# A change to a kernel

A Trainium2 kernel in raw Bass. Each change is traced through the code before it is run; then its result is given, and at the end why.

## The inputs

From the reference program:

~~~python
kernel_name = 'mk_audio_tower_d1_tok_audfeat512_r4_019199'
~~~

The reference program's inputs, by name, type and shape:

~~~text
x: float32 [128, 125, 128]
L0_tok_Wf: float32 [128, 128]
L0_tok_bf: float32 [128]
L0_tok_Wi: float32 [128, 128]
L0_tok_bi: float32 [128]
L0_tok_Wh: float32 [128, 128]
L0_tok_bh: float32 [128]
L0_attn_mask: bool [512, 512]
L0_attn_padding_mask: bool [4, 512]
L0_attn_wq: float32 [128, 128]
L0_attn_bq: float32 [128]
L0_attn_wk: float32 [128, 128]
L0_attn_bk: float32 [128]
L0_attn_wv: float32 [128, 128]
L0_attn_bv: float32 [128]
L0_attn_wg: float32 [128, 128]
L0_attn_bg: float32 [128]
L0_attn_wo: float32 [128, 128]
L0_attn_bo: float32 [128]
L0_attn_fc1_w: float32 [512, 128]
L0_attn_fc1_b: float32 [512]
L0_attn_fc2_w: float32 [128, 512]
L0_attn_fc2_b: float32 [128]
L0_attn_ln_ffn_g: float32 [512]
L0_attn_ln_ffn_b: float32 [512]
L0_attn_n0_g: float32 [128]
L0_attn_n0_b: float32 [128]
L0_attn_n1_g: float32 [128]
L0_attn_n1_b: float32 [128]
L0_ffn_router_w: float32 [64, 128]
L0_ffn_bias: float32 [64]
L0_ffn_shared_w_gate: float32 [2, 64, 128]
L0_ffn_shared_w_up: float32 [2, 64, 128]
L0_ffn_shared_w_down: float32 [2, 128, 64]
L0_ffn_w_gate: float32 [64, 64, 128]
L0_ffn_w_up: float32 [64, 64, 128]
L0_ffn_w_down: float32 [64, 128, 64]
~~~

## The kernel

This version passes the check below. Parts that the changes do not touch are left out, as marked.

~~~python
import concourse.bass as bass
from concourse import mybir
from contextlib import ExitStack
SEQS, T_IN, D = 128, 125, 128
T = T_IN + 1
GS = 4
GROUPS = SEQS // GS
N = GS * T
HEADS, KD = 8, 16
FC = 4
E, F = 64, 64
PAIRS = E // 2 + 1
# ... lines 13 to 36 stand in the diff
    fp32, f32r = mybir.dt.float32, mybir.dt.float32r
    bf16, fp16 = mybir.dt.bfloat16, mybir.dt.float16
# ... lines 39 to 41 left out
    with ctx:
# ... lines 43 to 46 left out
        def sem(name):
            return ctx.enter_context(nc.semaphore(name))
        whi = sb("whi", [128, 3, PAIRS * 128], f32r)
        wlo = sb("wlo", [128, 3, PAIRS * 128], f32r)
# ... lines 51 to 61 left out
        dmt = sb("dmt", [T, HEADS, T])
        dsum = sb("dsum", [T, HEADS])
        bdm = sb("bdm", [D, D])
        hm = sb("hm", [D, HEADS])
        keepm = sb("keepm", [D, N])
        before = sb("before", [T, T], bf16)
        all1 = sb("all1", [T, T], bf16)
        ones = sb("ones", [T, 1])
        mhalf = sb("mhalf", [T, GS * HEADS])
# ... lines 71 to 77 left out
        col = {n: cols[:, i:i + 1] for i, n in enumerate(
            ["bf", "bi", "bh", "bq", "bg", "bo", "n0_g", "n0_b", "n1_g", "n1_b", "fc2_b"])}
# ... lines 80 to 84 left out
        h0 = sb("h0", [D, N])
        bds = sb("bds", [D, GS * HEADS])
        a_small = sb("a_small", [T, 6, GS * HEADS])
# ... lines 88 to 90 left out
        b_sq = sb("b_sq", [D, 2, N])
        b_x1 = sb("b_x1", [D, N])
        b_mix = sb("b_mix", [D, N])
        hb = sb("hb", [D, N])
# ... lines 95 to 100 left out
        xh = sb("xh", [D, 2, N], f32r)
        xl = sb("xl", [D, 2, N], f32r)
        h1 = sb("h1", [D, 2, N])
# ... lines 104 to 111 left out
        FA = [bank("FA0"), bank("FA1")]
        FB = bank("FB")
        consts_in = sem("consts_in")
        stage_in = [sem(f"stage_in{i}") for i in range(FC)]
        setup_act, setup_dve, setup_pool, setup_pe = sem("setup_act"), sem("setup_dve"), sem("setup_pool"), sem("setup_pe")
        x_in, out_done = sem("x_in"), sem("out_done")
        a_pe, a_act, a_dve, a_pool = sem("a_pe"), sem("a_act"), sem("a_dve"), sem("a_pool")
        b_pe, b_act, b_dve, b_pool = sem("b_pe"), sem("b_act"), sem("b_dve"), sem("b_pool")
        gate_done, up_done, spread_done, down_done = sem("gate_done"), sem("up_done"), sem("spread_done"), sem("down_done")
        silu_done, prod_done, h_done = sem("silu_done"), sem("prod_done"), sem("h_done")
        hh_done, hl_done, out_ready = sem("hh_done"), sem("hl_done"), sem("out_ready")
        block = ctx.enter_context(nc.Block())
        def seqs(t, lo=0):
            return t.rearrange("p (s t) -> p s t", t=T)[:, :, lo:T]
        tile = [ar[:, i, 0:N] for i in range(8)]
        zv = [FA[0][:, 0:GS * T_IN], FA[1][:, 0:GS * T_IN]]
        zs = [v.rearrange("p (s t) -> p s t", t=T_IN) for v in zv]
        body = lambda t: seqs(t, 1)
# ... lines 130 to 132 left out
        osq = ar[0:T, 1, :]
        heads = lambda t: t.rearrange("p (g k) -> p g k", k=KD)
        over_heads = lambda t: t.unsqueeze(2).to_broadcast([T, GS * HEADS, KD])
# ... lines 136 to 141 left out
        router_out = FB[0:T, 0:GS * E].rearrange("p (s e) -> p s e", e=E)
        chunks = [(k, c, min(512, PAIRS * 128 - c)) for k in range(3) for c in range(0, PAIRS * 128, 512)]
        const_loads = [
# ... lines 145 to 152 left out
            (cols[:, 6:7], w["n0_g"]), (cols[:, 7:8], w["n0_b"]), (cols[:, 8:9], w["n1_g"]), (cols[:, 9:10], w["n1_b"]),
            (cols[:, 10:11], w["fc2_b"]), (wfc1[:, :], w["fc1"]), (wfc2[:, :, :], w["fc2"]), (bfc1[:, :], w["fc1_b"]),
            (lng[:, :], w["lng"]), (lnb[:, :], w["lnb"]), (jmat[:, :], w["jmat"]), (wrt[:, :], w["router"]),
            (brt[:, :], w["rbias"].to_broadcast([T, E])), (before[:, :], w["before"]), (all1[:, :], w["all1"]),
            (pick[:, :], w["pick"]),
# ... lines 158 to 173 stand in the diff
            return g * SHARED
        @block.sync
        def _(sp):
# ... lines 177 to 179 left out
            for n, (k, c, width) in enumerate(chunks):
                if n >= FC:
                    sp.wait_ge(setup_act, n - FC + 1)
                    sp.wait_ge(setup_pool, n - FC + 1)
                sp.dma_start(ff[:, n % FC, 0:width], w["experts"][:, k, c:c + width]).then_inc(stage_in[n % FC], 16)
# ... lines 185 to 204 stand in the diff
            mm = nc.tensor.matmul
            def one_pass(outp, lhs, rhs, start=True, stop=True):
# ... lines 207 to 209 left out
            def variance(dst, sq, n, start=True, stop=True):
                for s in range(GS):
                    last = mm(dst[0:T, s:s + 1], sq[:, s * T:(s + 1) * T], nth[:, n:n + 1], start=start and s == 0,
                              stop=stop and s == GS - 1, skip_group_check=True)
                return last
            def spread(dst, rs):
                for s in range(GS):
                    last = mm(dst[:, s * T:(s + 1) * T], rs[:, s:s + 1].to_broadcast([T, 128]), ident[:, :],
                              start=True, stop=True, is_transpose=True)
                return last
            def stage_a(p, a):
                if p == 0:
                    pe.wait_ge(x_in, 16 * (a + 1))
                    if from_group(a, 1):
# ... lines 224 to 260 stand in the diff
                           start=s == 0, stop=False, skip_group_check=True)
                    for h in range(HEADS):
                        mm(FA[0][0:T, :].rearrange("p (s c) -> p s c", c=D)[:, :, h * KD:(h + 1) * KD], dmt[:, h, :],
                           kv[:, :, D + h * KD:D + (h + 1) * KD], start=False, stop=h == HEADS - 1, skip_group_check=True)
                    for s in range(GS):
# ... lines 266 to 277 stand in the diff
                if p == 0:
                    pe.wait_ge(a_dve, did(A_DVE, "r", b))
                    if from_group(b, 1):
# ... lines 281 to 293 stand in the diff
                        mm(FB[:, 0:N], wfc1[:, j * D:(j + 1) * D], b_x1[:, :], start=True, stop=True).then_inc(b_pe, 1)
                if p == 11:
                    pe.wait_ge(b_dve, did(B_DVE, "hs2", b))
                    mm(FB[:, 0:N], jmat[:, :], b_mix[:, :], start=True, stop=True).then_inc(b_pe, 1)
                if p == 13:
                    pe.wait_ge(b_act, did(B_ACT, "fsq1", b))
                    pe.wait_ge(b_dve, did(B_DVE, "c_3", b))
                    variance(FB, b_sq[:, 0, :], 1, start=True, stop=False)
                    variance(FB, b_sq[:, 1, :], 1, start=False, stop=False).then_inc(b_pe, 1)
                if p == 14:
# ... lines 304 to 341 stand in the diff
                        for earlier in range(s):
                            last = mm(FB[0:T, s * E:(s + 1) * E], all1[:, :], mask[:, earlier, :], start=first, stop=False,
                                      skip_group_check=True)
                            first = False
                        if s < GS:
                            last = mm(FB[0:T, s * E:(s + 1) * E], before[:, :], mask[:, s, :], start=first, stop=False,
# ... lines 348 to 354 stand in the diff
                    last.then_inc(b_pe, 1)
            def product(dst, kind, p, hi, lo, start, stop):
                cs = slice(p * 128, (p + 1) * 128)
# ... lines 358 to 360 left out
            def down(p, g, n, buf):
                pe.wait_ge(hl_done, n + 1)
# ... lines 363 to 373 stand in the diff
                            pe.wait_ge(b_pool, did(B_POOL, "xl", g))
                        if from_group(g, 1) or p >= 2:
                            pe.wait_ge(silu_done, n - 1)
                        product(PG[b2], 0, p, xh[:, par, :], xl[:, par, :], True, True).then_inc(gate_done, 1)
                        if p >= 1:
                            pe.wait_ge(prod_done, routed_before(g) + p)
                        elif from_group(g, 1):
                            pe.wait_ge(h_done, n)
                        product(PU, 1, p, xh[:, par, :], xl[:, par, :], True, True).then_inc(up_done, 1)
                        if p != SHARED:
                            if p == 0:
                                pe.wait_ge(b_dve, did(B_DVE, "gt_lo", g))
                            if from_group(g, 1) or p >= 1:
                                pe.wait_ge(h_done, n)
                            mm(PB[:, 0:N], pick[:, p * 128:(p + 1) * 128], gt[:, :], start=True, stop=True)\
                                .then_inc(spread_done, 1)
                        if p >= LAG:
# ... lines 391 to 400 stand in the diff
                last = mm(FB[:, 0:1], wfc2[:, j, :], lnb[:, j:j + 1], start=j == 0, stop=j == FC - 1)
# ... lines 402 to 405 left out
            pipeline(pe, one)
            for p in range(PAIRS - LAG, PAIRS):
                n = (GROUPS - 1) * PAIRS + p
                down(p, GROUPS - 1, n, n % 2)
# ... lines 410 to 485 stand in the diff
                act.wait_ge(h_done, n + 1)
# ... lines 487 to 497 stand in the diff
                        if p == 1 and from_group(g, 1):
                            act.wait_ge(h_done, n - 1)
# ... lines 500 to 511 stand in the diff
            act.wait_ge(consts_in, CONSTS)
            act.wait_ge(setup_dve, 7)
            pipeline(act, one)
            n = GROUPS * PAIRS - 1
            split_h(n, n % 2, True)
        @block.gpsimd
        def _(pool):
# ... lines 519 to 544 stand in the diff
                        if from_group(g, 1) or p >= 2:
# ... lines 546 to 555 stand in the diff
                                   whi[:, k, c:c + width].bitcast(fp32), ALU.subtract).then_inc(setup_pool, 1)
            pool.wait_ge(setup_dve, 7)
            pipeline(pool, one)
        @block.vector
        def _(dve):
            tt, ts, stt = dve.tensor_tensor, dve.tensor_scalar, dve.scalar_tensor_tensor
            add, sub, mul = ALU.add, ALU.subtract, ALU.mult
            def stage_a(p, a):
# ... lines 564 to 662 stand in the diff
                    after("den1")
                    stt(a_small[:, 3, :], a_small[:, 3, :], -1.0, a_small[:, 3, :], mul, ALU.max).then_inc(a_dve, 1)
                    after("den2")
# ... lines 666 to 682 stand in the diff
                    stt(r_t[:, :], FA[1][:, 0:N], col["bo"], tile[2], add, add).then_inc(a_dve, 1)
            def stage_b(p, b, par):
                def after(step):
                    dve.wait_ge(b_dve, did(B_DVE, step, b))
                def var_eps(i, pe_step, eps):
                    dve.wait_ge(b_pe, did(B_PE, pe_step, b))
# ... lines 689 to 700 stand in the diff
                    tt(b_mix[:, :], b_mix[:, :], ff_tile[2], add).then_inc(b_dve, 1)
                    after("hs1")
                    tt(b_mix[:, :], b_mix[:, :], ff_tile[3], add).then_inc(b_dve, 1)
                if p in (11, 12):
                    dve.wait_ge(b_pe, did(B_PE, "mean", b))
                    for j in (2 * (p - 11), 2 * (p - 11) + 1):
# ... lines 707 to 732 stand in the diff
                    dve.memset(carrier[:, 0:1], 0.0)
                    for s in range(GS):
                        last = dve.max(top[:, s, :], lg[:, s, 0:E])
# ... lines 736 to 742 stand in the diff
                        last = dve.match_replace(matched[:, s, :], top[:, s, :], lg[:, s, :], -BIG)
                    last.then_inc(b_dve, 1)
# ... lines 745 to 757 stand in the diff
                    after("keep")
                    tt(nrun[:, :], nrun[:, :], FB[0:T, GS * E:(GS + 1) * E], sub).then_inc(b_dve, 1)
# ... lines 760 to 764 left out
                    after("gk")
# ... lines 766 to 772 stand in the diff
                    dve.tensor_copy(gt[:, :], FB[:, 0:N]).then_inc(b_dve, 1)
                    after("gt_hi")
                    tt(gt[E:2 * E, :], FB[E:2 * E, 0:N], gt[E:2 * E, :], sub).then_inc(b_dve, 1)
# ... lines 776 to 786 stand in the diff
                        dve.wait_ge(up_done, n + 1)
                        if p != SHARED:
                            if from_group(g, 1) or p >= 1:
                                dve.wait_ge(h_done, n)
                            tt(t_t[:, :], s_t[:, b2, :], PU[:, 0:N], mul).then_inc(prod_done, 1)
                            dve.wait_ge(prod_done, routed_before(g) + p + 1)
                            dve.wait_ge(spread_done, routed_before(g) + p + 1)
                            if from_group(g, 1) or p >= 2:
                                dve.wait_ge(hl_done, n - 1)
                            tt(h_t[:, b2, :], t_t[:, :], PB[:, 0:N], mul).then_inc(h_done, 1)
                        else:
                            dve.wait_ge(hl_done, n - 1)
# ... lines 799 to 808 stand in the diff
            dve.memset(h0[:, :], 0.5).then_inc(setup_dve, 4)
# ... lines 810 to 819 left out
            tt(cb[:, :], FB[:, 0:1], col["fc2_b"], add).then_inc(setup_dve, 1)
            dve.wait_ge(setup_dve, SETUP_DVE + 1)
            pipeline(dve, one)
            finish(GROUPS - 1, (GROUPS - 1) % 2)
def kernel(**inputs):
# ... lines 825 to 833 left out
    experts = np.empty((128, 3, PAIRS * 128), f32)
    for kind, (routed, shared) in enumerate((("w_gate", "shared_w_gate"), ("w_up", "shared_w_up"))):
# ... lines 836 to 842 left out
    decay = np.log(f32(1) - f32(2) ** (f32(-5) - np.arange(HEADS, dtype=f32))).astype(f32)
    dm = np.where(diff[None] >= 0, np.exp(diff[None] * decay[:, None, None]), 0).astype(f32)
# ... lines 845 to 850 left out
    arrays = {
# ... lines 852 to 860 left out
        "n1_g": column(i["L0_attn_n1_g"]), "n1_b": column(i["L0_attn_n1_b"]),
# ... lines 862 to 869 left out
        "hm": np.where(head[:, None] == np.arange(HEADS)[None, :], scale, 0).astype(f32),
# ... lines 871 to 881 left out
~~~

## The check

Each version is built for the chip and then run in the instruction-level simulator with its race detector on. The run must end, and the outputs must be finite and agree with the reference within bounds. A version can fail by a data race, a semaphore race, a deadlock, NaN or inf, wrong values, a read of memory that it has not written, or a refusal by the build. The simulator fills memory that was never written with NaN and refuses most reads of bytes that still belong to an earlier tile.

## Change 1, to the kernel above

~~~diff
--- before.py
+++ after.py
@@ -13,24 +13,27 @@
 SHARED = PAIRS - 1
 TOP_K = 6
 CAPACITY = SEQS * T * TOP_K * 2 // E
+SHIFT = 10
 LAG = 2
 BIG = 3.0e38
 A_PE = ["zf_zi", "zh", "center", "var", "spread", "kv", "qg", "outer", "mix", "turn", "wo"]
-A_ACT = ["zf", "zi", "zh", "abs", "exps", "c", "sq", "q", "g", "osq"]
+A_ACT = ["zf", "zi", "zh", "abs", "exps", "sq", "c", "q", "g", "osq"]
 A_DVE = ["mf", "mi", "mh", "n2", "d", "e", "m", "nd", "rd", "mr", "dm", "em",
          "ti", "tf", "pp", "pn", "a", "b", "den", "pd", "r1", "r2", "mv1", "mv2", "val", "s", "h1", "h2", "h3", "h",
          "ve", "src", "kv", "bd", "bds", "mu", "oc", "den1", "den2", "den3", "den4", "ovar", "ove", "on", "og", "r"]
-A_POOL = ["rs", "ors"]
+A_POOL = ["rs", "ors0", "ors1", "ors2", "ors3"]
 B_PE = ["center0", "var0", "spread0", "fc1_0", "fc1_1", "fc1_2", "fc1_3", "mean", "var1a", "var1b", "spread1", "fc2",
         "center2", "var2", "spread2", "center3", "var3", "spread3", "router", "rank", "turn"]
-B_ACT = ["c0", "sq0", "hb", "hp0", "hp1", "hp2", "hp3", "gelu", "fsq0", "fsq1", "fsq2", "fsq3", "rsb",
-         "c2", "sq2", "c3", "sq3", "xh", "exp"]
+B_ACT = ["sq0", "c0", "hb", "hp0", "hp1", "hp2", "hp3", "gelu", "fsq0", "fsq1", "fsq2", "fsq3", "rsb",
+         "sq2", "c2", "sq3", "c3", "xh", "exp"]
 B_DVE = ["ve0", "t0", "x1", "hs0", "hs1", "hs2", "c_0", "c_1", "c_2", "c_3", "ve1", "r2a", "r2",
          "ve2", "y", "h1", "ve3", "xf", "lg", "top", "big", "match", "mask", "shift",
          "z", "em", "sum", "keep", "nrun", "tot", "inv", "gk", "gate", "gt_hi", "gt_lo"]
 B_POOL = ["rs0", "rs1", "rs2", "rs3", "xl"]
 def did(steps, step, g):
     return g * len(steps) + steps.index(step) + 1
+def real(g):
+    return 0 <= g < GROUPS if isinstance(g, int) else True
 def from_group(g, n):
     return g >= n if isinstance(g, int) else True
 def audio_tower_kernel(nc, x, w, out):
@@ -158,16 +161,16 @@
         ]
         CONSTS = 16 * len(const_loads)
         SETUP_DVE = 8
-        def pipeline(eng, body):
-            body(-2, False, False, True)
-            body(-1, False, True, True)
-            body(0, True, True, True)
-            with eng.Fori(1, GROUPS - 3, 2) as g:
-                body(g, True, True, True, 1)
-                body(g + 1, True, True, True, 0)
-            body(GROUPS - 3, True, True, True)
-            body(GROUPS - 2, True, True, False)
-            body(GROUPS - 1, True, False, False)
+        def pipeline(eng, one):
+            for g in range(-3, 1):
+                one(g, g % 2)
+            with eng.Fori(0, GROUPS // 2 - 2) as pair_of_groups:
+                one(pair_of_groups * 2 + 1, 1)
+                one(pair_of_groups * 2 + 2, 0)
+            for g in range(GROUPS - 3, GROUPS):
+                one(g, g % 2)
+        def a_part(p, g):
+            return (p - SHIFT, g + 3) if p >= SHIFT else (p - SHIFT + PAIRS, g + 2)
         def pairs_before(g):
             return g * PAIRS
         def routed_before(g):
@@ -185,20 +188,16 @@
             def load_x(a):
                 sp.wait_ge(a_pe, did(A_PE, "zh", a - 1))
                 sp.dma_start(xin[:, :], x[:, bass.ds(a * GS, GS), :].rearrange("p s t -> p (s t)")).then_inc(x_in, 16)
-            def store(g):
+            def store(g, par):
                 sp.wait_ge(out_ready, g + 1)
-                par = sp_par[0]
                 sp.dma_start(out[:, bass.ds(g * N, N)], h1[:, par, :]).then_inc(out_done, 16)
-            sp_par = [0]
-            def one(g, moe, stage_b, stage_a, par=None):
-                if stage_a and from_group(g, -1):
-                    load_x(g + 2)
-                if moe and from_group(g, 1):
-                    sp_par[0] = (1 - par) if par is not None else (g - 1) % 2
-                    store(g - 1)
+            def one(g, par):
+                if real(g - 1):
+                    store(g - 1, 1 - par)
+                if real(g + 3) and from_group(g + 3, 1):
+                    load_x(g + 3)
             pipeline(sp, one)
-            sp_par[0] = (GROUPS - 1) % 2
-            store(GROUPS - 1)
+            store(GROUPS - 1, (GROUPS - 1) % 2)
             sp.wait_ge(out_done, 16 * GROUPS)
         @block.tensor
         def _(pe):
@@ -224,37 +223,37 @@
                         pe.wait_ge(a_dve, did(A_DVE, "r", a - 1))
                     mm(zv[0], wtok[:, 0, :], xin[:, :], start=True, stop=True)
                     mm(zv[1], wtok[:, 1, :], xin[:, :], start=True, stop=True).then_inc(a_pe, 1)
-                if p == 2:
+                if p == 1:
                     pe.wait_ge(a_act, did(A_ACT, "zf", a))
                     mm(zv[0], wtok[:, 2, :], xin[:, :], start=True, stop=True).then_inc(a_pe, 1)
-                if p == 17:
+                if p == 16:
                     pe.wait_ge(a_dve, did(A_DVE, "h", a))
                     pe.wait_ge(a_act, did(A_ACT, "zh", a))
                     center(FA[0], h0[:, :]).then_inc(a_pe, 1)
-                if p == 18:
+                if p == 17:
                     pe.wait_ge(a_act, did(A_ACT, "sq", a))
                     variance(FA[1], tile[1], 0).then_inc(a_pe, 1)
-                if p == 20:
+                if p == 18:
                     pe.wait_ge(a_pool, did(A_POOL, "rs", a))
                     spread(FA[0], a_small[:, 1, 0:GS]).then_inc(a_pe, 1)
-                if p == 21:
+                if p == 19:
                     pe.wait_ge(a_dve, did(A_DVE, "src", a))
                     for s in range(GS):
                         last = mm(FA[s // 2][0:T, (s % 2) * 2 * D:(s % 2 + 1) * 2 * D], tile[2][:, s * T:(s + 1) * T],
                                   wkv[:, :], start=True, stop=True)
                     last.then_inc(a_pe, 1)
-                if p == 22:
+                if p == 20:
                     pe.wait_ge(a_dve, did(A_DVE, "kv", a))
                     mm(FA[0][:, 0:N], wqgo[:, 0, :], tile[2], start=True, stop=True)
                     mm(FA[1][:, 0:N], wqgo[:, 1, :], tile[2], start=True, stop=True).then_inc(a_pe, 1)
-                if p == 23:
+                if p == 21:
                     pe.wait_ge(a_act, did(A_ACT, "g", a))
                     for s in range(GS):
                         mm(FA[0][:, s * D:(s + 1) * D], kv[:, s, 0:D], kv[:, s, D:2 * D], start=True, stop=True)
                     for s in range(GS):
                         last = mm(FA[1][:, s:s + 1], kv[:, s, 0:D], ones[:, :], start=True, stop=True)
                     last.then_inc(a_pe, 1)
-                if p == 24:
+                if p == 22:
                     pe.wait_ge(a_dve, did(A_DVE, "bds", a))
                     for s in range(GS):
                         mm(FA[0][0:T, s * D:(s + 1) * D], tile[6][:, s * T:(s + 1) * T], bdv[:, s, :],
@@ -266,12 +265,12 @@
                         last = mm(FA[1][0:T, s * HEADS:(s + 1) * HEADS], tile[6][:, s * T:(s + 1) * T],
                                   bds[:, s * HEADS:(s + 1) * HEADS], start=True, stop=True)
                     last.then_inc(a_pe, 1)
-                if p == 30:
+                if p == 28:
                     pe.wait_ge(a_dve, did(A_DVE, "on", a))
                     for s in range(GS):
                         last = nc.tensor.transpose(FA[0][:, s * T:(s + 1) * T], oc[:, s * D:(s + 1) * D], ident[:, :])
                     last.then_inc(a_pe, 1)
-                if p == 31:
+                if p == 29:
                     pe.wait_ge(a_dve, did(A_DVE, "og", a))
                     mm(FA[1][:, 0:N], wqgo[:, 2, :], tile[1], start=True, stop=True).then_inc(a_pe, 1)
             def stage_b(p, b, par):
@@ -281,13 +280,13 @@
                         pe.wait_ge(b_dve, did(B_DVE, "gt_lo", b - 1))
                     center(FB, r_t[:, :]).then_inc(b_pe, 1)
                 if p == 1:
-                    pe.wait_ge(b_act, did(B_ACT, "sq0", b))
+                    pe.wait_ge(b_act, did(B_ACT, "c0", b))
                     variance(FB, b_sq[:, 0, :], 0).then_inc(b_pe, 1)
-                if p == 3:
+                if p == 2:
                     pe.wait_ge(b_pool, did(B_POOL, "rs0", b))
                     spread(FB, b_small[:, 1, 0:GS]).then_inc(b_pe, 1)
                 for j in range(FC):
-                    if p == 4 + j:
+                    if p == 3 + j:
                         pe.wait_ge(b_dve, did(B_DVE, "x1", b))
                         if j:
                             pe.wait_ge(b_act, did(B_ACT, f"hp{j - 1}", b))
@@ -304,38 +303,38 @@
                     pe.wait_ge(b_act, did(B_ACT, "fsq3", b))
                     variance(FB, b_sq[:, 0, :], 1, start=False, stop=False)
                     variance(FB, b_sq[:, 1, :], 1, start=False, stop=True).then_inc(b_pe, 1)
-                if p == 16:
+                if p == 15:
                     pe.wait_ge(b_pool, did(B_POOL, "rs1", b))
                     spread(FB, b_small[:, 3, 0:GS]).then_inc(b_pe, 1)
-                if p == 17:
+                if p == 16:
                     pe.wait_ge(b_act, did(B_ACT, "rsb", b))
                     for j in range(FC):
                         last = mm(FB[:, 0:N], wfc2[:, j, :], ff_tile[j], start=j == 0, stop=j == FC - 1)
                     last.then_inc(b_pe, 1)
-                if p == 18:
+                if p == 17:
                     pe.wait_ge(b_dve, did(B_DVE, "r2", b))
                     center(FB, b_mix[:, :]).then_inc(b_pe, 1)
+                if p == 18:
+                    pe.wait_ge(b_act, did(B_ACT, "c2", b))
+                    variance(FB, b_sq[:, 0, :], 0).then_inc(b_pe, 1)
                 if p == 19:
-                    pe.wait_ge(b_act, did(B_ACT, "sq2", b))
-                    variance(FB, b_sq[:, 0, :], 0).then_inc(b_pe, 1)
-                if p == 21:
                     pe.wait_ge(b_pool, did(B_POOL, "rs2", b))
                     spread(FB, b_small[:, 5, 0:GS]).then_inc(b_pe, 1)
-                if p == 22:
+                if p == 20:
                     pe.wait_ge(b_dve, did(B_DVE, "h1", b))
                     center(FB, h1[:, par, :]).then_inc(b_pe, 1)
-                if p == 23:
-                    pe.wait_ge(b_act, did(B_ACT, "sq3", b))
+                if p == 21:
+                    pe.wait_ge(b_act, did(B_ACT, "c3", b))
                     variance(FB, b_sq[:, 0, :], 0).then_inc(b_pe, 1)
-                if p == 25:
+                if p == 22:
                     pe.wait_ge(b_pool, did(B_POOL, "rs3", b))
                     spread(FB, b_small[:, 7, 0:GS]).then_inc(b_pe, 1)
-                if p == 27:
+                if p == 23:
                     pe.wait_ge(b_dve, did(B_DVE, "xf", b))
                     for s in range(GS):
                         last = mm(FB[0:T, s * E:(s + 1) * E], b_c[:, s * T:(s + 1) * T], wrt[:, :], start=True, stop=True)
                     last.then_inc(b_pe, 1)
-                if p == 28:
+                if p == 25:
                     pe.wait_ge(b_dve, did(B_DVE, "mask", b))
                     first = True
                     for s in range(GS + 1):
@@ -348,7 +347,7 @@
                                       skip_group_check=True)
                             first = False
                     last.then_inc(b_pe, 1)
-                if p == 31:
+                if p == 29:
                     pe.wait_ge(b_dve, did(B_DVE, "gate", b))
                     for s in range(GS):
                         last = nc.tensor.transpose(FB[:, s * T:(s + 1) * T], g2[:, s, :], ident[:, :])
@@ -363,11 +362,9 @@
                 if p == 0 and from_group(g, 1):
                     pe.wait_ge(out_ready, g)
                 product(ACC, 2, p, hh[:, buf, :], hl[:, buf, :], p == 0, p == SHARED).then_inc(down_done, 1)
-            def one(g, moe, with_b, with_a, par=None):
-                if par is None:
-                    par = g % 2
+            def one(g, par):
                 for p in range(PAIRS):
-                    if moe:
+                    if real(g):
                         n = pairs_before(g) + p
                         b2 = (par + p) % 2
                         if p == 0:
@@ -391,10 +388,11 @@
                             down(p - LAG, g, n - LAG, b2)
                         elif from_group(g, 1):
                             down(PAIRS + p - LAG, g - 1, n - LAG, b2)
-                    if with_b:
+                    if real(g + 1):
                         stage_b(p, g + 1, 1 - par)
-                    if with_a:
-                        stage_a(p, g + 2)
+                    q, a = a_part(p, g)
+                    if real(a):
+                        stage_a(q, a)
             pe.wait_ge(consts_in, CONSTS)
             pe.wait_ge(setup_dve, SETUP_DVE - 1)
             for j in range(FC):
@@ -410,76 +408,78 @@
         @block.scalar
         def _(act):
             go = nc.scalar.activation
-            def stage_a(p, a):
-                if p == 1:
+            def stage_a(p, early, a):
+                if p == 1 and early:
                     act.wait_ge(a_pe, did(A_PE, "zf_zi", a))
                     go(body(tile[0]), zs[0], ACT.Identity, bias=col["bf"]).then_inc(a_act, 1)
                     go(body(tile[1]), zs[1], ACT.Identity, bias=col["bi"]).then_inc(a_act, 1)
-                if p == 3:
+                if p == 2 and not early:
                     act.wait_ge(a_pe, did(A_PE, "zh", a))
                     go(body(tile[2]), zs[0], ACT.Identity, bias=col["bh"]).then_inc(a_act, 1)
+                if p == 3 and not early:
                     act.wait_ge(a_dve, did(A_DVE, "mi", a))
                     go(body(tile[0]), body(tile[0]), ACT.Abs)
                     go(body(tile[1]), body(tile[1]), ACT.Abs).then_inc(a_act, 1)
-                if p == 7:
+                if p == 6 and not early:
                     act.wait_ge(a_act, did(A_ACT, "abs", a))
                     act.wait_ge(a_dve, did(A_DVE, "em", a))
                     for t, sign in ((tile[0], -1.0), (tile[1], -1.0), (tile[5], 1.0), (tile[4], 1.0), (step_t[:, :], 1.0),
                                     (tile[7], 1.0), (tile[3], -1.0), (tile[2], 1.0)):
                         last = go(body(t), body(t), ACT.Exp, scale=sign)
                     last.then_inc(a_act, 1)
-                if p == 18:
+                if p == 17 and early:
                     act.wait_ge(a_pe, did(A_PE, "center", a))
+                    go(tile[1], FA[0][:, 0:N], ACT.Square).then_inc(a_act, 1)
                     go(tile[0], FA[0][:, 0:N], ACT.Copy).then_inc(a_act, 1)
-                    go(tile[1], FA[0][:, 0:N], ACT.Square).then_inc(a_act, 1)
-                if p == 23:
+                if p == 21 and early:
                     act.wait_ge(a_pe, did(A_PE, "qg", a))
                     go(tile[6], FA[0][:, 0:N], ACT.Identity, bias=col["bq"]).then_inc(a_act, 1)
                     go(tile[7], FA[1][:, 0:N], ACT.Silu, bias=col["bg"]).then_inc(a_act, 1)
-                if p == 26:
+                if p == 23 and not early:
                     act.wait_ge(a_dve, did(A_DVE, "oc", a))
                     go(osq, oc, ACT.Square).then_inc(a_act, 1)
             def center_square(pe_step, b):
                 act.wait_ge(b_pe, did(B_PE, pe_step, b))
+                go(b_sq[:, 0, :], FB[:, 0:N], ACT.Square).then_inc(b_act, 1)
                 go(b_c[:, :], FB[:, 0:N], ACT.Copy).then_inc(b_act, 1)
-                go(b_sq[:, 0, :], FB[:, 0:N], ACT.Square).then_inc(b_act, 1)
-            def stage_b(p, b, par):
-                if p == 1:
+            def stage_b(p, early, b, par):
+                if p == 1 and early:
                     center_square("center0", b)
+                if p == 2 and not early:
                     if from_group(b, 1):
                         act.wait_ge(b_dve, did(B_DVE, "h1", b - 1))
                     go(hb[:, :], h0[:, :], ACT.Identity, bias=col["n1_b"]).then_inc(b_act, 1)
                 for j in range(FC):
-                    if p == 5 + j:
+                    if p == 4 + j and early:
                         act.wait_ge(b_pe, did(B_PE, f"fc1_{j}", b))
                         go(ff_tile[j], FB[:, 0:N], ACT.Identity, bias=bfc1[:, j:j + 1]).then_inc(b_act, 1)
-                if p == 9:
+                if p == 8 and not early:
                     act.wait_ge(b_act, did(B_ACT, "hp3", b))
                     for j in range(FC):
                         last = go(ff_tile[j], ff_tile[j], ACT.Gelu)
                     last.then_inc(b_act, 1)
-                if p == 12:
+                if p == 12 and not early:
                     for j in (0, 1):
                         act.wait_ge(b_dve, did(B_DVE, f"c_{j}", b))
                         go(b_sq[:, j, :], ff_tile[j], ACT.Square).then_inc(b_act, 1)
-                if p == 13:
+                if p == 14 and early:
                     act.wait_ge(b_pe, did(B_PE, "var1a", b))
                     for j in (2, 3):
                         act.wait_ge(b_dve, did(B_DVE, f"c_{j}", b))
                         go(b_sq[:, j - 2, :], ff_tile[j], ACT.Square).then_inc(b_act, 1)
-                if p == 17:
+                if p == 16 and early:
                     act.wait_ge(b_pe, did(B_PE, "spread1", b))
                     go(b_mix[:, :], FB[:, 0:N], ACT.Copy).then_inc(b_act, 1)
-                if p == 19:
+                if p == 18 and early:
                     center_square("center2", b)
-                if p == 23:
+                if p == 21 and early:
                     center_square("center3", b)
-                if p == 26:
+                if p == 23 and not early:
                     act.wait_ge(b_dve, did(B_DVE, "xf", b))
                     if from_group(b, 2):
                         act.wait_ge(up_done, pairs_before(b - 1))
                     go(xh[:, par, :], b_c[:, :], ACT.Copy).then_inc(b_act, 1)
-                if p == 29:
+                if p == 25 and not early:
                     act.wait_ge(b_dve, did(B_DVE, "shift", b))
                     go(ee, ee, ACT.Exp).then_inc(b_act, 1)
             def split_h(n, buf, has_down):
@@ -487,11 +487,9 @@
                 if has_down:
                     act.wait_ge(down_done, n - 1)
                 go(hh[:, buf, :], h_t[:, buf, :], ACT.Copy).then_inc(hh_done, 1)
-            def one(g, moe, with_b, with_a, par=None):
-                if par is None:
-                    par = g % 2
+            def one(g, par):
                 for p in range(PAIRS):
-                    if moe:
+                    if real(g):
                         n = pairs_before(g) + p
                         b2 = (par + p) % 2
                         act.wait_ge(gate_done, n + 1)
@@ -500,12 +498,17 @@
                         elif p != 1 and (from_group(g, 1) or p >= 2):
                             act.wait_ge(prod_done, routed_before(g) + p - 1)
                         go(s_t[:, b2, :], PG[b2][:, 0:N], ACT.Silu).then_inc(silu_done, 1)
-                        if from_group(g, 1) or p >= 1:
-                            split_h(n - 1, 1 - b2, from_group(g, 1) or p >= 3)
-                    if with_b:
-                        stage_b(p, g + 1, 1 - par)
-                    if with_a:
-                        stage_a(p, g + 2)
+                    q, a = a_part(p, g)
+                    if real(g + 1):
+                        stage_b(p, True, g + 1, 1 - par)
+                    if real(a):
+                        stage_a(q, True, a)
+                    if real(g) and (from_group(g, 1) or p >= 1):
+                        split_h(n - 1, 1 - b2, from_group(g, 1) or p >= 3)
+                    if real(g + 1):
+                        stage_b(p, False, g + 1, 1 - par)
+                    if real(a):
+                        stage_a(q, False, a)
             for n, (k, c, width) in enumerate(chunks):
                 act.wait_ge(stage_in[n % FC], 16 * (n // FC + 1))
                 go(whi[:, k, c:c + width], ff[:, n % FC, 0:width], ACT.Copy).then_inc(setup_act, 1)
@@ -519,26 +522,26 @@
             def power(sem_done, dst, src, width):
                 pool.tensor_tensor(dst, src, mhalf[:, 0:width], ALU.pow).then_inc(sem_done, 1)
             def stage_a(p, a):
-                if p == 19:
+                if p == 16:
                     pool.wait_ge(a_dve, did(A_DVE, "ve", a))
                     power(a_pool, a_small[:, 1, 0:GS], a_small[:, 0, 0:GS], GS)
-                if p == 27:
-                    pool.wait_ge(a_dve, did(A_DVE, "ove", a))
-                    power(a_pool, a_small[:, 5, :], a_small[:, 4, :], GS * HEADS)
+                for i in range(GS):
+                    if p == 23 + i:
+                        pool.wait_ge(a_dve, did(A_DVE, "ove", a))
+                        hs = slice(i * HEADS, (i + 1) * HEADS)
+                        power(a_pool, a_small[:, 5, hs], a_small[:, 4, hs], HEADS)
             def stage_b(p, b, par):
-                for i, at in enumerate((2, 15, 20, 24)):
+                for i, at in enumerate((0, 13, 17, 20)):
                     if p == at:
                         pool.wait_ge(b_dve, did(B_DVE, f"ve{i}", b))
                         power(b_pool, b_small[:, 2 * i + 1, 0:GS], b_small[:, 2 * i, 0:GS], GS)
-                if p == 26:
+                if p == 22:
                     pool.wait_ge(b_act, did(B_ACT, "xh", b))
                     pool.tensor_tensor(xl[:, par, :], b_c[:, :], xh[:, par, :].bitcast(fp32), ALU.subtract)\
                         .then_inc(b_pool, 1)
-            def one(g, moe, with_b, with_a, par=None):
-                if par is None:
-                    par = g % 2
+            def one(g, par):
                 for p in range(PAIRS):
-                    if moe:
+                    if real(g):
                         n = pairs_before(g) + p
                         b2 = (par + p) % 2
                         pool.wait_ge(hh_done, n + 1)
@@ -546,10 +549,11 @@
                             pool.wait_ge(down_done, n - 1)
                         pool.tensor_tensor(hl[:, b2, :], h_t[:, b2, :], hh[:, b2, :].bitcast(fp32), ALU.subtract)\
                             .then_inc(hl_done, 1)
-                    if with_b:
+                    if real(g + 1):
                         stage_b(p, g + 1, 1 - par)
-                    if with_a:
-                        stage_a(p, g + 2)
+                    q, a = a_part(p, g)
+                    if real(a):
+                        stage_a(q, a)
             for n, (k, c, width) in enumerate(chunks):
                 pool.wait_ge(setup_act, n + 1)
                 pool.tensor_tensor(wlo[:, k, c:c + width], ff[:, n % FC, 0:width],
@@ -564,99 +568,99 @@
                 def after(step):
                     dve.wait_ge(a_dve, did(A_DVE, step, a))
                 B = [body(t) for t in tile]
-                if p == 2:
+                if p == 1:
                     dve.wait_ge(a_act, did(A_ACT, "zf", a))
                     ts(B[3], B[0], 0.0, None, ALU.min).then_inc(a_dve, 1)
                     dve.wait_ge(a_act, did(A_ACT, "zi", a))
                     ts(B[4], B[1], 0.0, None, ALU.min).then_inc(a_dve, 1)
-                if p == 3:
+                if p == 2:
                     dve.wait_ge(a_act, did(A_ACT, "zh", a))
                     ts(B[5], B[2], 0.0, None, ALU.min).then_inc(a_dve, 1)
                     ts(B[6], B[2], 0.0, 2.0, ALU.max, mul).then_inc(a_dve, 1)
-                if p == 4:
+                if p == 3:
                     after("mi")
                     tt(B[3], B[4], B[3], sub).then_inc(a_dve, 1)
                     after("d")
                     tt(body(e_t[:, :]), B[3], B[5], add).then_inc(a_dve, 1)
-                if p == 5:
+                if p == 4:
                     after("e")
                     dve.tensor_tensor_scan(tile[4], keepm[:, :], e_t[:, :], 0.0, mul, ALU.max).then_inc(a_dve, 1)
                     after("n2")
                     ts(B[2], B[3], 0.0, None, ALU.min).then_inc(a_dve, 1)
                     after("nd")
                     ts(B[3], B[3], 0.0, None, ALU.max).then_inc(a_dve, 1)
-                if p == 6:
+                if p == 5:
                     after("rd")
                     tt(B[7], B[4], B[3], sub).then_inc(a_dve, 1)
                     tt(body(step_t[:, :]), seqs(tile[4])[:, :, 0:T_IN], B[4], sub).then_inc(a_dve, 1)
                     after("dm")
                     tt(B[4], body(e_t[:, :]), B[4], sub).then_inc(a_dve, 1)
-                if p == 8:
+                if p == 7:
                     dve.wait_ge(a_act, did(A_ACT, "exps", a))
                     ts(B[1], B[1], 1.0, None, add).then_inc(a_dve, 1)
                     ts(B[0], B[0], 1.0, None, add).then_inc(a_dve, 1)
                     after("ti")
                     stt(B[5], B[5], 1.0, B[1], add, mul).then_inc(a_dve, 1)
-                if p == 9:
+                if p == 8:
                     after("tf")
                     stt(B[6], B[6], 1.0, B[0], add, mul).then_inc(a_dve, 1)
                     tt(B[3], B[3], B[1], mul).then_inc(a_dve, 1)
-                if p == 10:
+                if p == 9:
                     tt(B[2], B[2], B[0], mul).then_inc(a_dve, 1)
                     after("b")
                     tt(B[3], B[3], B[2], add).then_inc(a_dve, 1)
                     after("den")
                     tt(B[2], B[3], B[5], mul).then_inc(a_dve, 1)
-                if p in (11, 12):
+                if p in (10, 11):
                     after("pd")
-                    half = B[2][:, (p - 11) * 2:(p - 11) * 2 + 2, :]
+                    half = B[2][:, (p - 10) * 2:(p - 10) * 2 + 2, :]
                     dve.reciprocal(half, half).then_inc(a_dve, 1)
-                if p == 13:
+                if p == 12:
                     after("r2")
                     tt(B[6], B[6], B[2], mul).then_inc(a_dve, 1)
                     after("mv1")
                     tt(B[6], B[6], B[3], mul).then_inc(a_dve, 1)
-                if p == 14:
+                if p == 13:
                     after("mv2")
                     tt(body(val_t[:, :]), B[6], B[4], mul).then_inc(a_dve, 1)
                     after("val")
                     dve.tensor_tensor_scan(tile[0], step_t[:, :], val_t[:, :], 0.0, mul, add).then_inc(a_dve, 1)
-                if p == 15:
+                if p == 14:
                     after("s")
                     tt(B[7], B[7], B[0], mul).then_inc(a_dve, 1)
                     after("h1")
                     tt(B[7], B[7], B[1], mul).then_inc(a_dve, 1)
-                if p == 16:
+                if p == 15:
                     after("h2")
                     tt(B[7], B[7], B[2], mul).then_inc(a_dve, 1)
                     after("h3")
                     if from_group(a, 1):
                         dve.wait_ge(b_act, did(B_ACT, "hb", a - 1))
                     tt(body(h0[:, :]), B[7], B[5], mul).then_inc(a_dve, 1)
-                if p == 18:
+                if p == 17:
                     dve.wait_ge(a_pe, did(A_PE, "var", a))
                     ts(a_small[:, 0, 0:GS], FA[1][0:T, 0:GS], 1e-5, None, add).then_inc(a_dve, 1)
-                if p == 20:
+                if p == 18:
                     dve.wait_ge(a_pe, did(A_PE, "spread", a))
                     tt(tile[2], tile[0], FA[0][:, 0:N], mul).then_inc(a_dve, 1)
-                if p == 21:
+                if p == 19:
                     dve.wait_ge(a_pe, did(A_PE, "kv", a))
                     bias2 = bkv[:, :].unsqueeze(1).to_broadcast([T, 2, 2 * D])
                     for i in (0, 1):
                         last = tt(kv[:, 2 * i:2 * i + 2, :], FA[i][0:T, :].rearrange("p (s c) -> p s c", c=2 * D), bias2, add)
                     last.then_inc(a_dve, 1)
-                if p == 23:
+                if p == 21:
                     dve.wait_ge(a_pe, did(A_PE, "outer", a))
                     tt(bdv, FA[0][:, :].rearrange("p (s c) -> p s c", c=D),
                        bdm[:, :].unsqueeze(1).to_broadcast([D, GS, D]), mul).then_inc(a_dve, 1)
                     tt(bds[:, :].rearrange("p (s h) -> p s h", h=HEADS), FA[1][:, 0:GS].unsqueeze(2).to_broadcast([D, GS, HEADS]),
                        hm[:, :].unsqueeze(1).to_broadcast([D, GS, HEADS]), mul).then_inc(a_dve, 1)
-                if p == 24:
+                if p == 22:
                     dve.wait_ge(a_pe, did(A_PE, "mix", a))
                     dve.tensor_reduce(a_small[:, 2, :], heads(FA[0][0:T, :]), AX, add).then_inc(a_dve, 1)
                     after("mu")
                     stt(heads(oc), over_heads(a_small[:, 2, :]), -1.0 / KD, heads(FA[0][0:T, :]), mul, add).then_inc(a_dve, 1)
-                if p == 25:
+                if p == 23:
                     tt(a_small[:, 3, :].rearrange("p (s h) -> p s h", h=HEADS),
                        FA[1][0:T, 0:GS * HEADS].rearrange("p (s h) -> p s h", h=HEADS),
                        dsum[:, :].unsqueeze(1).to_broadcast([T, GS, HEADS]), add).then_inc(a_dve, 1)
@@ -666,17 +670,17 @@
                     ts(a_small[:, 3, :], a_small[:, 3, :], 1.0, None, ALU.max).then_inc(a_dve, 1)
                     after("den3")
                     stt(a_small[:, 3, :], a_small[:, 3, :], 1e-6, a_small[:, 3, :], mul, mul).then_inc(a_dve, 1)
-                if p == 26:
+                if p == 24:
                     dve.wait_ge(a_act, did(A_ACT, "osq", a))
                     dve.tensor_reduce(a_small[:, 2, :], heads(osq), AX, add).then_inc(a_dve, 1)
                     after("ovar")
                     stt(a_small[:, 4, :], a_small[:, 2, :], 1.0 / KD, a_small[:, 3, :], mul, add).then_inc(a_dve, 1)
-                if p == 30:
-                    dve.wait_ge(a_pool, did(A_POOL, "ors", a))
+                if p == 28:
+                    dve.wait_ge(a_pool, did(A_POOL, "ors3", a))
                     tt(heads(oc), heads(oc), over_heads(a_small[:, 5, :]), mul).then_inc(a_dve, 1)
                     dve.wait_ge(a_pe, did(A_PE, "turn", a))
                     tt(tile[1], tile[7], FA[0][:, 0:N], mul).then_inc(a_dve, 1)
-                if p == 32:
+                if p == 30:
                     dve.wait_ge(a_pe, did(A_PE, "wo", a))
                     if from_group(a, 1):
                         dve.wait_ge(b_pe, did(B_PE, "center0", a - 1))
@@ -689,12 +693,12 @@
                     ts(b_small[:, 2 * i, 0:GS], FB[0:T, 0:GS], eps, None, add).then_inc(b_dve, 1)
                 if p == 1:
                     var_eps(0, "var0", 1e-5)
-                if p == 3:
+                if p == 2:
                     dve.wait_ge(b_pe, did(B_PE, "spread0", b))
                     tt(b_x1[:, :], b_c[:, :], FB[:, 0:N], mul).then_inc(b_dve, 1)
                     after("t0")
                     ts(b_x1[:, :], b_x1[:, :], col["n0_g"], col["n0_b"], mul, add).then_inc(b_dve, 1)
-                if p == 10:
+                if p == 9:
                     dve.wait_ge(b_act, did(B_ACT, "gelu", b))
                     tt(b_mix[:, :], ff_tile[0], ff_tile[1], add).then_inc(b_dve, 1)
                     after("hs0")
@@ -707,26 +711,26 @@
                         tt(ff_tile[j], ff_tile[j], FB[:, 0:N], sub).then_inc(b_dve, 1)
                 if p == 14:
                     var_eps(1, "var1b", 1e-6)
-                if p == 17:
+                if p == 16:
                     dve.wait_ge(b_pe, did(B_PE, "fc2", b))
                     tt(b_mix[:, :], b_mix[:, :], FB[:, 0:N], mul).then_inc(b_dve, 1)
                     after("r2a")
                     stt(b_mix[:, :], b_mix[:, :], cb[:, :], b_x1[:, :], add, add).then_inc(b_dve, 1)
+                if p == 18:
+                    var_eps(2, "var2", 1e-5)
                 if p == 19:
-                    var_eps(2, "var2", 1e-5)
-                if p == 21:
                     dve.wait_ge(b_pe, did(B_PE, "spread2", b))
                     tt(b_x1[:, :], b_c[:, :], FB[:, 0:N], mul).then_inc(b_dve, 1)
                     after("y")
                     if from_group(b, 2):
                         dve.wait_ge(out_done, 16 * (b - 1))
                     stt(h1[:, par, :], b_x1[:, :], col["n1_g"], hb[:, :], mul, add).then_inc(b_dve, 1)
-                if p == 23:
+                if p == 21:
                     var_eps(3, "var3", 1e-5)
-                if p == 25:
+                if p == 22:
                     dve.wait_ge(b_pe, did(B_PE, "spread3", b))
                     tt(b_c[:, :], b_c[:, :], FB[:, 0:N], mul).then_inc(b_dve, 1)
-                if p == 27:
+                if p == 23:
                     dve.wait_ge(b_pe, did(B_PE, "router", b))
                     tt(lg[:, :, 0:E], router_out, brt[:, :].unsqueeze(1).to_broadcast([T, GS, E]), add).then_inc(b_dve, 1)
                     after("lg")
@@ -736,7 +740,7 @@
                     last.then_inc(b_dve, 1)
                     after("top")
                     dve.memset(top[:, :, TOP_K:8], BIG).then_inc(b_dve, 1)
-                if p == 28:
+                if p == 24:
                     after("big")
                     dve.memset(carrier[:, 1:2], 0.0)
                     for s in range(GS):
@@ -745,13 +749,13 @@
                     after("match")
                     tt(mask[:, :, :], matched[:, :, 0:E], lg[:, :, 0:E], ALU.not_equal).then_inc(b_dve, 1)
                     tt(ee, lg[:, :, 0:E], per_seq(top[:, :, 0]), sub).then_inc(b_dve, 1)
-                if p == 29:
+                if p == 26:
                     dve.wait_ge(b_act, did(B_ACT, "exp", b))
                     dve.tensor_reduce(b_small[:, 0, 4:8], ee, AX, add).then_inc(b_dve, 1)
                     tt(gk, ee, mask[:, :, :], mul).then_inc(b_dve, 1)
                     after("em")
                     dve.tensor_reduce(b_small[:, 1, 4:8], gk, AX, add).then_inc(b_dve, 1)
-                if p == 30:
+                if p == 27:
                     dve.wait_ge(b_pe, did(B_PE, "rank", b))
                     stt(ee, router_out, float(CAPACITY), nrun[:, :].unsqueeze(1).to_broadcast([T, GS, E]), sub, ALU.is_lt)\
                         .then_inc(b_dve, 1)
@@ -766,7 +770,7 @@
                     for half in (0, 1):
                         last = tt(g2[:, :, half * E:(half + 1) * E], gk, per_seq(b_small[:, 3, 4:8]), mul)
                     last.then_inc(b_dve, 1)
-                if p == 32:
+                if p == 31:
                     dve.wait_ge(b_pe, did(B_PE, "turn", b))
                     if from_group(b, 1):
                         dve.wait_ge(spread_done, b * SHARED)
@@ -776,11 +780,9 @@
             def finish(g, par):
                 dve.wait_ge(down_done, pairs_before(g + 1))
                 tt(h1[:, par, :], h1[:, par, :], ACC[:, 0:N], add).then_inc(out_ready, 1)
-            def one(g, moe, with_b, with_a, par=None):
-                if par is None:
-                    par = g % 2
+            def one(g, par):
                 for p in range(PAIRS):
-                    if moe:
+                    if real(g):
                         n = pairs_before(g) + p
                         b2 = (par + p) % 2
                         dve.wait_ge(silu_done, n + 1)
@@ -799,10 +801,11 @@
                             stt(h_t[:, b2, :], s_t[:, b2, :], 0.5, PU[:, 0:N], mul, mul).then_inc(h_done, 1)
                         if p == LAG - 1 and from_group(g, 1):
                             finish(g - 1, 1 - par)
-                    if with_b:
+                    if real(g + 1):
                         stage_b(p, g + 1, 1 - par)
-                    if with_a:
-                        stage_a(p, g + 2)
+                    q, a = a_part(p, g)
+                    if real(a):
+                        stage_a(q, a)
             dve.memset(e_t[:, :], 0.0)
             dve.memset(step_t[:, :], 0.0)
             dve.memset(val_t[:, :], 0.5)
~~~

### Trace

1. Hunks, in order.
- Constants: SHIFT=10. A_ACT swaps "c" and "sq"; B_ACT does the same for groups 0, 2 and 3. "ors" becomes ors0..ors3. `real` is added.
- `pipeline`: groups -3..31 with `one(g, par)`; `a_part` maps p to (q, a).
- sync: store and load_x follow the new group offsets (h1, xin, x_in, out_ready).
- PE: step numbers move for FA[0], FA[1] and FB; the stage B variances now wait on "c0", "c2", "c3". The stage A variance still waits on "sq".
- ACT: Square comes before Copy; stages split into early and late parts around split_h.
- Pool: the `ors` power is cut into four 8-column slices; step numbers move.
- DVE: step numbers move, "ors3" replaces "ors", and `one` is rebuilt.

2. Pipeline coverage. GROUPS=32. The first loop gives g=-3,-2,-1,0. Fori runs 14 times, giving 1,2 up to 27,28. The last loop gives 29,30,31. Parity of g is 1 for the first Fori call and 0 for the second, so the literals agree. Every group is visited once.

3. Mapping. At p=10..32, `a_part` gives q=0..22 for a=g+3. At p=0..9 it gives q=23..32 for a=g+2. For a=0, q=0..22 run at g=-3 and q=23..32 at g=-2. For a=1, q=0..22 run at g=-2, p=10..32. Stage B for b runs in group b-1, so b=0 runs at g=-1. The distance between the A front and stage B has grown: in group g, A starts g+3 while B works on g+1.

4. Step lists against code order. PE stage A: zf_zi at q0, zh 1, center 16, var 17, spread 18, kv 19, qg 20, outer 21, mix 22, turn 28, wo 29; the list agrees. ACT: zf, zi at 1, zh 2, abs 3, exps 6, then sq, c at 17, q, g at 21, osq at 23; agrees. Pool: rs at 16, ors0..3 at 23..26; agrees. Step values therefore name the intended instructions.

5. Stage A centering at q=17, a=0, g=-3, p=27. ACT issues:
`go(tile[1], FA[0][:, 0:N], ACT.Square).then_inc(a_act, 1)`
`go(tile[0], FA[0][:, 0:N], ACT.Copy).then_inc(a_act, 1)`
The list gives sq=6 and c=7. PE at q=17 has `pe.wait_ge(a_act, did(A_ACT, "sq", a))`, so it passes at 6. In the old order "sq" came second, and that wait covered the Copy too. Is the Copy now covered by another wait?

6. Following the chain for a=0:
- PE variance into FA[1] after a_act≥6. It does not touch FA[0], so this instruction is harmless.
- DVE q=17 waits "var" and writes a_small[:,0].
- Pool q=16 waits "ve" and produces "rs".
- PE q=18 waits only `a_pool` "rs", then `spread(FA[0], ...)` writes FA[0].
- DVE q=18 waits only `a_pe` "spread", then `tt(tile[2], tile[0], FA[0][:, 0:N], mul)` reads tile[0].
Each link descends from a_act≥6. None requires a_act≥7. At g=-3 neither `real(g)` nor `real(g+1)` holds, so no other wait intervenes. The next PE wait on a_act is "g" at q=21.

7. Consequences. PE's spread write to FA[0] is unordered with ACT's Copy reading the same bank, and DVE's read of tile[0] is unordered with the Copy that writes it. The Trainium skill's PSUM page says two engines on one bank and quadrant at once is a collision and asks for semaphore guarding by bank. ACT being a FIFO orders the start of Copy after Square on ACT; it gives PE and DVE no completion signal for Copy. The intervening steps may give Copy time, but no semaphore fixes that. This suspicion stands.

8. The same swap in stage B. Variance overwrites FB itself, and PE waits "c0", "c2", "c3", each second in its pair. That wait covers both FB reads and the b_c write. Closed.

9. h0 lifetime. DVE q=15 has `if from_group(a, 1): dve.wait_ge(b_act, did(B_ACT, "hb", a - 1))`. For a=1 this is at g=-2, p=25, and needs b_act ≥ 0*19+3 = 3. Who raises b_act? Only ACT stage B with b=0, at g=-1; hb is at p=2, late. Can ACT get there? At g=-2, p=27, ACT q=17 waits "center" of a=1; PE q=16 waits "h" of a=1; DVE increments "h" only after the blocked wait. The cycle is DVE → ACT → PE → DVE. ACT never reaches g=-1. This is a deadlock on every schedule, if the run reaches it.

10. Time order of the two. The unordered accesses are at g=-3, p=27 and 28, for a=0. For a=0 the hb wait is skipped because from_group(0,1) is false, so nothing stops the run before them. The deadlock is one whole group later. A detector that follows ordering through semaphores meets the race first.

11. Pool slices. ors0..ors3 cover columns 0..31 of a_small[:,5]; DVE waits "ors3", the last in the list. All cores' completion gates each increment, and count 5 needs all earlier increments. Closed. Pool reads mhalf[:, 0:8], within its 32 columns.

12. Pool stage B steps. At p=13 Pool waits ve1, made by DVE at p=14. DVE's h at p=14 needs hl_done≥n-1, pairs through p=12; Pool has already issued pair 13. PE's p=14 down needs pair 12. No cycle. At p=22 Pool waits xh, produced by ACT at p=23 late; that needs h of pair 22 from DVE and down of pair 20 from PE, both available. Closed.

13. r_t. DVE "r" for a is at group a-2, p=7, after waiting "center0" of a-1, issued at group a-2, p=0. The stage B read for a comes at group a-1. Closed.

14. Weighing. Two faults stand: the uncovered Copy at a=0 (race on FA[0] and tile[0]) and the hb wait at a=1 (certain deadlock). The missing ordering is a property of the semaphores on every schedule, and the accesses happen first. The forecast is a data race; a detector that needed actual overlap could instead let the run go on to the deadlock.

Verdict before the run: it fails with a data race (chance of passing: 2 in 100).

### Result

The version failed with a data race.

~~~text
PsumBankConflict: PSUM bank conflict (core 0): PE WRITE(FA0) and the earlier Activation READ(FA0) both use PSUM bank 5, partitions 0-31, and nothing orders them: the earlier instruction is Activation instruction #42 and engine PE is only synchronized with Activation instructions through #41.
Prior Instruction I-4543 : ACT Activation out=[dt.float32@ar_set:[[4096, 128], [1, 504]]] in=[dt.float32@FA0_set:[[512, 128], [1, 504]], 0, 1, 0] func=ActivationFunctionType.Copy  update:S[a_act]++1
Current Instruction I-261 :  PE Matmult wait:S[a_pool]>=1 out=[dt.float32@FA0_set:[[512, 128], [1, 126]]] in=[dt.float32@ident_set:[[126, 126], [1, 126]], dt.float32@a_small_set+32:[[192, 126], [0, 128]]] start_tensor_calc=True stop_tensor_calc=True is_transpose=True tile_size=(128, 128) tile_position=(0, 0) 
~~~

## Trying a fix

Steps 5 to 7 found it: Activation #42 is the Copy reading FA0, #41 the Square; PE's spread matmul, waiting `a_pool`>=1, inherits only "sq". PE must wait "c". Step 9's deadlock also needs `hb` copied before the next `h0` write, without extra SBUF.

~~~diff
--- before.py
+++ after.py
@@ -25,6 +25,6 @@
 B_PE = ["center0", "var0", "spread0", "fc1_0", "fc1_1", "fc1_2", "fc1_3", "mean", "var1a", "var1b", "spread1", "fc2",
         "center2", "var2", "spread2", "center3", "var3", "spread3", "router", "rank", "turn"]
-B_ACT = ["sq0", "c0", "hb", "hp0", "hp1", "hp2", "hp3", "gelu", "fsq0", "fsq1", "fsq2", "fsq3", "rsb",
-         "sq2", "c2", "sq3", "c3", "xh", "exp"]
+B_ACT = ["sq0", "c0", "hp0", "hp1", "hp2", "hp3", "gelu", "fsq0", "fsq1", "fsq2", "fsq3", "rsb",
+         "sq2", "c2", "hb", "sq3", "c3", "xh", "exp"]
 B_DVE = ["ve0", "t0", "x1", "hs0", "hs1", "hs2", "c_0", "c_1", "c_2", "c_3", "ve1", "r2a", "r2",
          "ve2", "y", "h1", "ve3", "xf", "lg", "top", "big", "match", "mask", "shift",
@@ -232,5 +232,5 @@
                     center(FA[0], h0[:, :]).then_inc(a_pe, 1)
                 if p == 17:
-                    pe.wait_ge(a_act, did(A_ACT, "sq", a))
+                    pe.wait_ge(a_act, did(A_ACT, "c", a))
                     variance(FA[1], tile[1], 0).then_inc(a_pe, 1)
                 if p == 18:
@@ -432,4 +432,6 @@
                     go(tile[1], FA[0][:, 0:N], ACT.Square).then_inc(a_act, 1)
                     go(tile[0], FA[0][:, 0:N], ACT.Copy).then_inc(a_act, 1)
+                    if not from_group(a, 1):
+                        go(hb[:, :], h0[:, :], ACT.Identity, bias=col["n1_b"])
                 if p == 21 and early:
                     act.wait_ge(a_pe, did(A_PE, "qg", a))
@@ -446,8 +448,4 @@
                 if p == 1 and early:
                     center_square("center0", b)
-                if p == 2 and not early:
-                    if from_group(b, 1):
-                        act.wait_ge(b_dve, did(B_DVE, "h1", b - 1))
-                    go(hb[:, :], h0[:, :], ACT.Identity, bias=col["n1_b"]).then_inc(b_act, 1)
                 for j in range(FC):
                     if p == 4 + j and early:
@@ -473,4 +471,7 @@
                 if p == 18 and early:
                     center_square("center2", b)
+                if p == 20 and not early:
+                    act.wait_ge(b_dve, did(B_DVE, "h1", b))
+                    go(hb[:, :], h0[:, :], ACT.Identity, bias=col["n1_b"]).then_inc(b_act, 1)
                 if p == 21 and early:
                     center_square("center3", b)
@@ -635,6 +636,6 @@
                     tt(B[7], B[7], B[2], mul).then_inc(a_dve, 1)
                     after("h3")
-                    if from_group(a, 1):
-                        dve.wait_ge(b_act, did(B_ACT, "hb", a - 1))
+                    if from_group(a, 2):
+                        dve.wait_ge(b_act, did(B_ACT, "hb", a - 2))
                     tt(body(h0[:, :]), B[7], B[5], mul).then_inc(a_dve, 1)
                 if p == 17:
~~~

Waiting "c" orders the Copy before the spread and DVE's read. Stage B of b now saves `h0` of b+1 at p=20, after "h1" of b and before the p=25 overwrite. Group 0 is saved after centering; the wait on "exps" of group 1 covers that read. The last group's copy is an unused repeat. B_ACT keeps 19 names. The remaining risk is an unprinted alias or another lifetime that the shift shortened. Chance of passing: 82 in 100.

The patched version passed the check.

The pass confirms that the reordered waits and the moved `hb` copy satisfy the check together; no run tested the `hb` hunks alone, and the patched version was not run on a chip. The fault is cured with more order than needed: the variance, which writes `FA[1]`, now waits for the Copy as well, so their overlap is given up. The "c" wait could stand before `spread(FA[0], ...)` instead, with the variance back on "sq".

## Why change 1 failed

A wait for a count on `a_act`, which ACT alone raises in order, covers the steps up to that count and none after it. Before the change "sq" was the later of the pair, so PE's wait for it covered both reads of `FA[0]`.

The Trainium skill's PSUM page gives the rule that decides: accesses of two engines to one bank and quadrant need a semaphore. That page says an actual overlap raises a collision error and colliding reads mostly return wrong data. A chip is therefore exposed too, though the intervening steps may let the Copy finish first; not run.

For the fault in step 9 the rule is that a wait may not name a step that cannot run until that wait has passed. `h0` is one buffer, so the copy into `hb` has to read it before the next group's write, and after "h1" has read the old `hb`.

The trace in hindsight. Steps 5 to 7 decided the race, and step 10 put it ahead of the other fault; the result settles that order. The DVE read of `tile[0]` in step 7 is not named by the message.

Step 9's deadlock was never run: the race stopped the first run, and the only try mended both. Recounted, it holds. The patched version lacks this cycle: group 0's `hb` is copied at g=-3, p=27, and DVE's wait on "hb" starts with a=2, for a copy that ACT issues at g=-1, p=20, before DVE's p=25.

To carry over. When two instructions that signal one semaphore swap places, recheck each wait that named the formerly later one. It may no longer cover the other instruction's reads and writes, here the read of `FA[0]` and the write of `tile[0]`. When a stage moves to an earlier group, recheck that the readers of its single buffers still come before the next write.
